# A change to a kernel

A Trainium2 kernel in raw Bass. Each change is traced through the code before it is run; then its result is given, and at the end why.

## The inputs

The reference program's inputs, by name, type and shape:

~~~text
x: float32 [3125, 128]
src: int32 [53125]
dst: int32 [53125]
edge_type_16: int32 [53125]
edge_type_32: int32 [53125]
L0_gnn_self_weight: float32 [128, 128]
L0_gnn_bases: float32 [2, 128, 128]
L0_gnn_base_weights: float32 [16, 2]
L1_gnn_basis: float32 [2, 4, 128, 128]
L1_gnn_comp: float32 [2, 32, 4]
L1_gnn_loop_w: float32 [2, 128, 128]
L1_gnn_bias: float32 [2, 128]
L2_gnn_W: float32 [128, 128]
L2_gnn_b: float32 [128]
L3_gnn_Wq: float32 [128, 128]
L3_gnn_bq: float32 [128]
L3_gnn_Wk: float32 [128, 128]
L3_gnn_bk: float32 [128]
L3_gnn_Wv: float32 [128, 128]
L3_gnn_bv: float32 [128]
~~~

## The kernel

This version passes the check below. Parts that the changes do not touch are left out, as marked.

~~~python
import math
from contextlib import ExitStack
import concourse.bass as bass
from concourse import mybir
F32 = mybir.dt.float32
BF16 = mybir.dt.bfloat16
I32 = mybir.dt.int32
ALU = mybir.AluOpType
ACT = mybir.ActivationFunctionType
AX_X = mybir.AxisListType.X
P = 128
N = 3125
E = 53125
D = 128
NT = 25
NP = NT * P
EC = 416
EP = EC * P
R16, R32 = 16, 32
NCO = 10
HEADS, HD = 8, 16
GR = 2
NG = EC // GR
# ... lines 24 to 31 stand in the diff
PB = 4
CSTEP = 8
NSTEP = EC // CSTEP
LEAD = 12
LOADS = 32
KB = 26
CB = EC // KB
QC = 4
NQ = EC // QC
# ... lines 41 to 57 stand in the diff
C_ID = 0
C_I = C_ID + P
C_REL = C_I + NSW
# ... lines 61 to 66 left out
C_W = C_LIM4 + NQ
# ... lines 68 to 95 left out
def bc(ap, axis, n):
    ap = ap.unsqueeze(axis)
    return ap.broadcast_to([*ap.shape[:axis], n, *ap.shape[axis + 1:]])
def program(nc, a, out):
    ctx = ExitStack()
    def sb(name, shape, dt=F32):
        return ctx.enter_context(nc.sbuf_tensor(name, shape, dt))
    def dram(name, shape, dt=F32):
        return nc.dram_tensor(name, shape, dt).ap()
    with ctx:
# ... lines 106 to 110 left out
        con = sb("con", [P, C_W])
        dst_s = sb("dst_s", [P, EC], I32)
        base4 = sb("base4", [P, NQ], I32)
# ... lines 114 to 128 stand in the diff
        return ctx.enter_context(nc.psum_tensor(name, shape, F32))
    def sem(name):
        return ctx.enter_context(nc.semaphore(name))
    ident = con[:, C_ID:C_ID + P]
# ... lines 133 to 140 left out
    b_rows = sb("b_rows", [1, 6 * D])
# ... lines 142 to 148 stand in the diff
    late_r = sb("late_r", [1, NG])
    npass_f = sb("npass_f", [1, 3])
    npass_i = sb("npass_i", [1, 1], I32)
    base_w = sb("base_w", [1, NG], I32)
    rel_0 = sb("rel_0", [P, EC])
    rel = sb("rel", [P, EC])
# ... lines 155 to 167 stand in the diff
    y = sb("y", [P, 2, D])
# ... lines 169 to 184 left out
    p_c = psum("p_c", [P, 512])
# ... lines 186 to 191 stand in the diff
    s_S, s_mm, s_added = sem("s_S"), sem("s_mm"), sem("s_added")
    s_pick, s_eq, s_cmm, s_cf = sem("s_pick"), sem("s_eq"), sem("s_cmm"), sem("s_cf")
    s_xtr, s_xtc, s_o, s_tanh = sem("s_xtr"), sem("s_xtc"), sem("s_o"), sem("s_tanh")
    s_y, s_bs, s_ba, s_std, s_rs, s_done = (sem(f"s_{k}") for k in ("y", "bs", "ba", "std", "rs", "done"))
    s_qkv, s_kv, s_st = sem("s_qkv"), sem("s_kv"), sem("s_st")
# ... lines 197 to 200 left out
    L = [
# ... lines 202 to 206 left out
        Layer(3, d["h"][3], "relu_res", 1, None, [w_lin[:]], None, b_rows[:, 2 * D:3 * D], None, XA, XB),
    ]
    END = NG + 20
    def tile_at(i):
# ... lines 211 to 216 stand in the diff
            eng.reg_add(turn, turn, 1)
            eng.sem_inc(s_end, 1)
            eng.wait_ge(s_go, eng.snap(turn, min_val=1, max_val=1000))
            eng.nop(nofuse=True)
    block = nc.Block()
    with block:
        @block.sync
        def _(sp):
# ... lines 225 to 238 left out
            sp.wait_ge(s_qz, 1)
# ... lines 240 to 245 stand in the diff
                            rows = slice(t * P, (t + 1) * P)
                            sp.wait_ge(s_kv, t + 1)
                            sp.dma_start(d["kv"][rows, :], kv_s[:, t % 3, :]).then_inc(s_kvst[t % 3], 16)
                            sp.wait_ge(s_q[4], t + 1)
                            sp.dma_start(d["q"][rows, :], q_s[:, t % 3].rearrange("p s d -> p (s d)")).then_inc(s_qst[t % 3], 16)
# ... lines 251 to 364 left out
        def _(act):
# ... lines 366 to 391 left out
            def deviation(l, t):
# ... lines 393 to 395 left out
                act.activation(std[:, t % 2, :], mv[:, t % 2, 1:2], ACT.Sqrt, bias=con[:, C_EPS:C_EPS + 1],
                               scale=1.0).then_inc(s_std, 1)
            def qkv_out(l, t):
                act.wait_ge(s_qkv, t + 1)
                if t >= 3:
                    act.wait_ge(s_kvst[t % 3], 16 * (t // 3))
# ... lines 402 to 407 stand in the diff
                            coef_out(s)
                        if l.self_term is not None and (t := tile_at(i + 1)) is not None:
                            copy_transposed(l, t)
                        if l.kind in ("tanh", "tanh_res") and (t := tile_at(i - 4)) is not None:
# ... lines 412 to 421 left out
        def _(dve):
# ... lines 423 to 481 left out
            def factors(l, g):
# ... lines 483 to 492 left out
                for k in range(GR):
                    c = c0 + k
                    last = dve.scalar_tensor_tensor(S[:, slot + k, 0:l.nb * W].rearrange("p (b w) -> p b w", w=W),
# ... lines 496 to 498 left out
            def add(l, g):
                if g % LOADS == 0:
                    n = min(LOADS, NG - g)
                    dve.load(base_regs[0:n], base_w[0:1, g:g + n])
                off = dve.snap(base_regs[g % LOADS], min_val=0, max_val=BMAX)
                if g > 0:
                    dve.wait_ge(s_added, g)
                dve.wait_ge(s_mm, g + 1)
                place = agg[:, 0:l.nb, bass.ds(off, W)]
                dve.tensor_tensor(place, place, p_g[:, g % PB, 0:l.nb * W].rearrange("p (b w) -> p b w", w=W),
                                  ALU.add).then_inc(s_added, 1)
            def residual(l, t):
# ... lines 511 to 515 left out
                if l.kind == "res":
                    dve.tensor_tensor(y[:, t % 2, :], p_o[:, 0:D], l.x_res[:, t, :], ALU.add).then_inc(s_y, 1)
                else:
                    dve.scalar_tensor_tensor(y[:, t % 2, :], p_o[:, 0:D], 0.0, l.x_res[:, t, :], ALU.max,
                                             ALU.add).then_inc(s_y, 1)
            def normalise(l, t):
# ... lines 522 to 527 stand in the diff
                    dve.wait_ge(s_kv, t + 1)
# ... lines 529 to 542 left out
            for l in L:
                dve.tensor_copy(rel[:], rel_0[:]).then_inc(s_lay, 1)
                dve.tensor_copy(base_w[:], base_b[0:1, :]).then_inc(s_lay, 1)
                dve.memset(agg[:, 0:l.nb, :], 0.0).then_inc(s_lay, 1)
# ... lines 547 to 552 stand in the diff
                            coef_eq(s)
# ... lines 554 to 583 left out
                    dve.wait_ge(s_end, dve.snap(turn, min_val=1, max_val=1000) * 4)
# ... lines 585 to 591 stand in the diff
        return ctx.enter_context(nc.psum_tensor(name, shape, F32))
    def sem(name):
# ... lines 594 to 619 stand in the diff
    ohn = sb("ohn", [P, 2, CB, QR * WA], BF16)
# ... lines 621 to 629 stand in the diff
    R2 = sb("R2", [1, 2, P])
    pen_b = sb("pen_b", [1, 2, 2, HEADS, CB + 1])
    RB = sb("RB", [1, HEADS, KB + 1])
    fut = sb("fut", [1, 2, HEADS, KB + 1])
    ic = sb("ic", [P, 2])
# ... lines 635 to 647 stand in the diff
    std = sb("std2", [P, 2, 1])
    rstd = sb("rstd2", [P, 2, 1])
    o_s = sb("o_s", [P, OR, D])
    p_oh = psum("p_oh", [P, QC * P])
    p_qe = psum("p_qe", [P, 2, QC * D])
    p_sT = psum("p_sT", [P, 512])
# ... lines 654 to 664 stand in the diff
        sem(f"a_{k}") for k in ("fb", "rows", "r0", "pen", "scan", "carry", "r2", "cols", "ic", "fb2", "m", "d"))
    s_ex, s_bk, s_ps, s_df, s_a1, s_al, s_rsc, s_s01, s_pv, s_mm, s_add = (
        sem(f"a_{k}") for k in ("ex", "bk", "ps", "df", "a1", "al", "rsc", "s01", "pv", "mm", "add"))
    s_z1, s_z2, s_ot, s_po, s_y, s_bs, s_ba, s_std, s_rs, s_done = (
        sem(f"a_{k}") for k in ("z1", "z2", "ot", "po", "y", "bs", "ba", "std", "rs", "done"))
    s_qw = [sem(f"s_qw{k}") for k in range(QRING)]
    s_os = [sem(f"s_os{k}") for k in range(OR)]
    per_sweep = range(s_lay.num, s_os[OR - 1].num + 1)
    def in_step(k):
        return [t for t in range(NT) if POST_AT[t] == k]
    def posted_before(k):
# ... lines 676 to 682 stand in the diff
            eng.reg_add(turn, turn, 1)
            eng.sem_inc(s_end, 1)
            eng.wait_ge(s_go, eng.snap(turn, min_val=1, max_val=1000))
            eng.nop(nofuse=True)
    def flat(ap):
        return ap.rearrange("p h c -> p (h c)")
    block = nc.Block()
# ... lines 690 to 703 stand in the diff
            regs = [sp.alloc_register(f"qoff{k}") for k in range(QRING)]
            def window(q):
# ... lines 706 to 710 left out
                sp.dma_start(QW[:, q % QRING, :], d["q"][bass.ds(off, WA), :].rearrange("n (s d) -> (n s) d", s=QR)).then_inc(s_qw[q % QRING], 16)
            def store(t):
                rows = min(N - t * P, P)
                sp.wait_ge(s_done, t + 1)
# ... lines 715 to 721 stand in the diff
                    for t in in_step(k - 1):
                        store(t)
                for k in range(OR):
                    sp.wait_ge(s_os[k], 16 * len(range(k, NT, OR)))
# ... lines 726 to 736 stand in the diff
                        pool.wait_ge(s_pv, (c - KRING) // QC + 2)
                    pool.indirect_dma_start(G[:, c % KRING, :], None, d["kv"],
                                            bass.IndirectOffsetOnAxis(ap=idx[:, c:c + 1], axis=0)
                                            ).then_inc(s_ar[c // QC % KQ], 16)
            passes(pool, ns, turn, body)
        @block.tensor
        def _(pe):
# ... lines 744 to 750 stand in the diff
                    pe.wait_ge(s_ohn, k + 1)
                if q > 0:
                    pe.wait_ge(s_ohc, q)
                for c in range(QC):
                    last = pe.matmul(p_oh[0:QR * WA, c * P:(c + 1) * P], ohn[:, k % 2, j * QC + c, :], idb[:],
                                     start=True, stop=True)
                last.then_inc(s_oh, 1)
            def queries(q):
                pe.wait_ge(s_ohc, q + 1)
                pe.wait_ge(s_qw[q % QRING], 16 * (q // QRING + 1))
                if q >= 2:
                    pe.wait_ge(s_prod, q - 1)
                for c in range(QC):
                    last = pe.matmul(p_qe[:, q % 2, c * D:(c + 1) * D], oht[:, q % QRING, c * P:(c + 1) * P],
                                     QW[:, q % QRING, :], start=True, stop=True)
# ... lines 766 to 773 stand in the diff
                pe.wait_ge(s_r2, k + 1)
                pe.matmul(p_sm[:, X_COL:X_COL + 1], R2[0:1, 0, :], one, start=True, stop=True)
                pe.matmul(p_sm[:, X_COL + 1:X_COL + 2], R2[0:1, 1, :], one, start=True,
                          stop=True).then_inc(s_cols, 1)
            def difference(k):
                pe.wait_ge(s_m, k + 1)
                pe.matmul(p_sm[:, X_DIF:X_DIF + 1], con[:, C_SL:C_SL + P], M[:, (k - 1) % 2, P - 1:P], start=True,
                          stop=False)
                pe.matmul(p_sm[:, X_DIF:X_DIF + 1], con[:, C_SF:C_SF + P], M[:, k % 2, 0:1], start=False,
                          stop=True).then_inc(s_df, 1)
# ... lines 784 to 790 stand in the diff
                pe.wait_ge(s_pv, q + 1)
                if j == 0:
                    pe.wait_ge(s_s01, k + 1)
                if q >= 2:
                    pe.wait_ge(s_add, q - 1)
                for c in range(QC):
# ... lines 797 to 803 stand in the diff
                pe.wait_ge(s_sc, k + 1)
# ... lines 805 to 855 stand in the diff
            def one_hot_copy(q):
                act.wait_ge(s_oh, q + 1)
                if q >= QRING:
                    act.wait_ge(s_qe, q - QRING + 1)
                act.activation(oht[:, q % QRING, :], p_oh[0:QR * WA, :], ACT.Copy).then_inc(s_ohc, 1)
# ... lines 861 to 869 left out
            def rows_ordered(k):
                act.wait_ge(s_scan, k + 1)
                act.activation(R2[0:1, 0].rearrange("p (c h) -> p h c", h=HEADS), R1[0:1, 0, :, 0:CB], ACT.Copy)
                act.activation(R2[0:1, 1].rearrange("p (c h) -> p h c", h=HEADS), R1[0:1, 1, :, 1:CB + 1],
                               ACT.Copy).then_inc(s_r2, 1)
            def columns_copy(k):
                act.wait_ge(s_cols, k + 1)
                act.activation(ic[:], p_sm[:, X_COL:X_COL + 2], ACT.Copy).then_inc(s_ic, 1)
            def weights(k):
                act.wait_ge(s_d, k + 1)
# ... lines 880 to 891 stand in the diff
            def deviation(t):
                act.wait_ge(s_ba, t + 1)
                if t >= 2:
                    act.wait_ge(s_rs, t - 1)
# ... lines 896 to 916 stand in the diff
                    if nxt:
                        one_hot_copy(4 * k + 6)
                        one_hot_copy(4 * k + 7)
# ... lines 920 to 958 stand in the diff
            add_regs = [dve.alloc_register(f"place{k}") for k in range(QRING)]
            first_reg = [dve.alloc_register(f"first{k}") for k in range(QRING)]
            def sweep_start():
                at = dve.snap(turn, min_val=0, max_val=NSW - 1)
                dve.tensor_copy(cur[:], tab[:, bass.ds(at, 1), :].rearrange("p a b -> p (a b)")).then_inc(s_lay, 1)
                dve.wait_ge(s_lay, 1)
# ... lines 965 to 980 stand in the diff
                dve.tensor_tensor(ohn[:, k % 2].rearrange("p c (w s) -> p c w s", s=QR), bc(bc(iota, 1, CB), 3, QR),
                                  bc(bc(rel[:, k * CB:(k + 1) * CB], 2, WA), 3, QR), ALU.is_equal).then_inc(s_ohn, 1)
            def products(q, landed):
                j, slot = q % 4, q * QC % KRING
                dve.wait_ge(s_qe, q + 1)
                dve.wait_ge(s_ar[q % KQ], landed[q % KQ >= NQ % KQ] + 16 * QC * (q // KQ + 1))
                dve.tensor_tensor(prod[:, j * QC:(j + 1) * QC, :], p_qe[:, q % 2].rearrange("p (c d) -> p c d", d=D),
                                  G[:, slot:slot + QC, 0:D], ALU.mult).then_inc(s_prod, 1)
            def head_sums(k):
                dve.wait_ge(s_prod, 4 * k + 4)
                for step, n in enumerate((64, 32, 16, 8)):
                    if step:
                        dve.wait_ge(s_tree, 4 * k + step)
                    dve.tensor_tensor(prod[:, :, 0:n], prod[:, :, 0:n], prod[:, :, n:2 * n], ALU.add).then_inc(s_tree, 1)
                dve.wait_ge(s_tree, 4 * k + 4)
                here = SC[:, k * CB:(k + 1) * CB, :]
                dve.tensor_tensor(here, here, prod[:, :, 0:HEADS], ALU.add).then_inc(s_sc, 1)
# ... lines 998 to 1005 left out
            def row_max(k):
# ... lines 1007 to 1015 left out
                last = dve.tensor_copy(RB[0:1, :, k], R1[0:1, 1, :, 0])
                if k + 1 < KB:
                    dve.tensor_copy(R0[0:1, 0, :, 0], R1[0:1, 0, :, CB])
                    last = dve.tensor_copy(R0[0:1, 1, :, CB], fut[0:1, 1, :, k + 2])
                last.then_inc(s_carry, 1)
            def segment_max(k):
                dve.wait_ge(s_ic, k + 1)
                scans(k, ic[:, 0:1], ic[:, 1:2]).then_inc(s_fb2, 1)
                dve.wait_ge(s_fb2, k + 1)
                dve.tensor_tensor(M[:, k % 2, :], FB[:, 0, :], FB[:, 1, :], ALU.max).then_inc(s_m, 1)
                dve.wait_ge(s_m, k + 1)
                dve.tensor_tensor(Dt[:], p_sT[:, 0:P], M[:, k % 2, :], ALU.subtract).then_inc(s_d, 1)
            def window_factors(k):
                if k > 0:
                    dve.wait_ge(s_mm, 4 * k)
                dve.tensor_tensor(S01[:], bc(iota, 1, CB), bc(rel[:, k * CB:(k + 1) * CB], 2, WA),
                                  ALU.is_equal).then_inc(s_s01, 1)
            def fade_log(k):
                dve.wait_ge(s_df, k)
                dve.tensor_scalar(al[:, 0:1], p_sm[:, X_DIF:X_DIF + 1], 0.0, cont[:, k:k + 1], ALU.min,
# ... lines 1036 to 1046 stand in the diff
                    dve.load(first_reg[0:n], base4[0:1, 4 * k:4 * (k + n):4])
                off = dve.snap(first_reg[(k - 1) % QRING], min_val=0, max_val=BMAX)
                dve.wait_ge(s_al, k)
                dve.wait_ge(s_add, 4 * k)
                place = agg[:, 0:2, bass.ds(off, 1)]
                dve.tensor_scalar(place, place, al[:, 1:2], None, ALU.mult).then_inc(s_rsc, 1)
            def add(q):
                k, j = q // 4, q % 4
                if q % QRING == 0:
                    dve.load(add_regs, base_w[0:1, q:q + QRING])
                off = dve.snap(add_regs[q % QRING], min_val=0, max_val=BMAX)
                if k > 0 and j == 0:
# ... lines 1059 to 1081 stand in the diff
                dve.bn_aggr(mv[:, t % 2, :], bn6[:, t % 2, :]).then_inc(s_ba, 1)
            def normalise(t):
# ... lines 1084 to 1088 left out
                dve.tensor_scalar(o_s[:, t % OR, :], y[:, t % 2, :], mv[:, t % 2, 0:1], rstd[:, t % 2, :], ALU.subtract,
                                  ALU.mult).then_inc(s_done, 1)
            with dve.Fori(0, ns):
                now_at = dve.snap(turn, min_val=0, max_val=1000)
# ... lines 1093 to 1138 stand in the diff
                dve.sem_clear(per_sweep)
                dve.sem_inc(s_go, 1)
def layout(i):
# ... lines 1142 to 1144 left out
    chunks = lambda v: f(v.reshape(EC, P).T)
    steps = lambda v: v.reshape(NSTEP, 4, 2, P).transpose(0, 2, 1, 3).reshape(NSTEP // 4, 4, 2, 512)
    src = edges(i["src"], 0)
    ends = edges(i["dst"], N).reshape(NG, GR * P)
    flat = np.concatenate([[-1], edges(i["dst"], PAD_DST), [-1]]).astype(np.int32)
# ... lines 1150 to 1193 left out
~~~

## The check

Each version is built for the chip and then run in the instruction-level simulator with its race detector on. The run must end, and the outputs must be finite and agree with the reference within bounds. A version can fail by a data race, a semaphore race, a deadlock, NaN or inf, wrong values, a read of memory that it has not written, or a refusal by the build. The simulator fills memory that was never written with NaN and refuses most reads of bytes that still belong to an earlier tile.

## Change 1, to the kernel above

~~~diff
--- before.py
+++ after.py
@@ -24,8 +24,6 @@
 W = 24
 BMAX = NP + 8
 AGW = BMAX + W
-AGA = BMAX + 40
-PRELUDE = 12
 GRING = 64
 GP = GRING // GR
 SRING = 4
@@ -41,17 +39,22 @@
 WA = 40
 QR = 3
 NSW = 164
-KRING = 56
+KRING = 64
 KQ = KRING // QC
 QRING = 8
 OR = 3
+AGA = BMAX + WA
+T_ROW = KB * (P + 1)
+T_FUT = T_ROW + KB * 2 * (CB + 1)
+T_TAB = T_FUT + HEADS * (KB + 1)
+T_W = T_TAB + NSW * 4
 def ready(t, size):
     share = min(1.0, P * (t + 1) / N)
     return min(EP // size, math.ceil((share * E + 5 * math.sqrt(E * share * (1 - share))) / size) + 1)
 READY = [ready(t, GR * P) for t in range(NT)]
 TILE_AT = {r: t for t, r in enumerate(READY)}
 READY4 = [ready(t, QC * P) for t in range(NT)]
-POST_AT = [math.ceil(r / 4) for r in READY4]
+POST_AT = [math.ceil(r / 4) + 1 for r in READY4]
 PAD_DST = 4095
 LOW = -1.0e30
 EPS = 1e-5
@@ -114,15 +117,24 @@
         n_f = sb("n_f", [P, 4])
         ns_i = sb("ns_i", [1, 1], I32)
         x3 = sb("x3", [P, NT, D])
+        idx = sb("idx", [P, EC], I32)
+        shared = sb("shared", [P, T_W])
+        cont = sb("cont", [P, KB])
         with ExitStack() as mid:
-            sum_layers(nc, mid, a, d, con, dst_s, base4, n_f, ns_i, x3)
-        attention(nc, ctx, a, out, d, con, dst_s, base4, n_f, ns_i, x3)
+            sum_layers(nc, mid, a, d, con, dst_s, base4, n_f, ns_i, x3, idx, shared, cont)
+        attention(nc, ctx, out, d, con, dst_s, base4, ns_i, x3, idx, shared, cont)
 class Layer:
     def __init__(self, n, table, kind, nb, f0, weights, self_term, bias, x_in, x_res, x_out):
         self.n, self.table, self.kind, self.nb, self.f0 = n, table, kind, nb, f0
         self.weights, self.self_term, self.bias = weights, self_term, bias
         self.x_in, self.x_res, self.x_out = x_in, x_res, x_out
-def sum_layers(nc, ctx, a, d, con, dst_s, base4, n_f, ns_i, x3):
+def tables(shared):
+    pen = shared[:, 0:T_ROW].rearrange("p (k e) -> p k e", k=KB)
+    pen_r = shared[0:1, T_ROW:T_FUT].rearrange("p (k b c) -> p k b c", k=KB, b=2)
+    pen_f = shared[0:1, T_FUT:T_TAB].rearrange("p (h k) -> p h k", h=HEADS)
+    tab = shared[:, T_TAB:T_W].rearrange("p (s f) -> p s f", f=4)
+    return pen, pen_r, pen_f, tab
+def sum_layers(nc, ctx, a, d, con, dst_s, base4, n_f, ns_i, x3, idx, shared, cont):
     def sb(name, shape, dt=F32):
         return ctx.enter_context(nc.sbuf_tensor(name, shape, dt))
     def psum(name, shape):
@@ -142,7 +154,6 @@
     wrel = sb("wrel", [P, 2 * NCO])
     wsplit = sb("wsplit", [P, 3, 2 * NCO], BF16)
     wrest = sb("wrest", [P, 2, 2 * NCO])
-    idx = sb("idx", [P, EC], I32)
     base_b = sb("base_b", [P, NG], I32)
     last_r = sb("last_r", [1, NG], I32)
     span_r = sb("span_r", [1, 2, NG], I32)
@@ -155,13 +166,24 @@
     typ_b = sb("typ_b", [NSTEP, 4, 512], BF16)
     pick_b = sb("pick_b", [NSTEP, NSTEP // 4 * P], BF16)
     oht = sb("oht", [P, 2, 512], BF16)
-    coef = sb("coef", [P, EC, NCO])
+    coef = shared[:, 0:EC * NCO].rearrange("p (c f) -> p c f", f=NCO)
+    pen, pen_r, pen_f, tab = tables(shared)
     XA = sb("XA", [P, NT, D])
     XB = x3
     H = sb("H", [P, NT, D])
     typ = H[0:NSTEP].rearrange("p t d -> p (t d)")[:, 0:4 * 512].bitcast(I32).rearrange("p (f e) -> p f e", f=4)
     pick = XB[0:NSTEP].rearrange("p t d -> p (t d)")[:, 0:NSTEP // 4 * P]
     agg = sb("agg", [P, 4, AGW])
+    spare = agg[:, 1:4, :].rearrange("p b n -> p (b n)")
+    dT = spare[:, 0:KB * (P + 2)].bitcast(I32).rearrange("p (k e) -> p k e", k=KB)
+    o_1 = KB * (P + 2)
+    ends = spare[0:1, o_1:o_1 + 2 * (EC + 1)].bitcast(I32).rearrange("p (b c) -> p b c", b=2)
+    o_2 = o_1 + 2 * (EC + 1)
+    eq_r = spare[0:1, o_2:o_2 + 2 * EC].rearrange("p (b c) -> p b c", b=2)
+    o_3 = o_2 + 2 * EC
+    later, back, width = (spare[:, o_3 + k * NSW:o_3 + (k + 1) * NSW] for k in range(3))
+    eq_f = sb("eq_f", [1, KB])
+    bends = sb("bends", [P, 2, KB], I32)
     G = sb("G", [P, GRING, D])
     S = sb("S", [P, SRING * GR, 4 * W])
     xt_s = sb("xt_s", [P, 2, D])
@@ -186,6 +208,7 @@
     s_idx, s_dst, s_typ, s_con, s_x, s_ww, s_b = (sem(f"s_{k}") for k in ("idx", "dst", "typ", "con", "x", "ww", "b"))
     s_prep, s_np, s_lay = sem("s_prep"), sem("s_np"), sem("s_lay")
     s_b4, s_n4, s_qz, s_qzd = sem("s_b4"), sem("s_n4"), sem("s_qz"), sem("s_qzd")
+    s_dT, s_rows, s_tab = sem("s_dT"), sem("s_rows"), sem("s_tab")
     s_end, s_go = sem("s_end"), sem("s_go")
     s_arr = [sem(f"s_arr{k}") for k in range(GP)]
     s_pass = sem("s_pass")
@@ -211,6 +234,12 @@
         return TILE_AT.get(i)
     def step_at(i):
         return i // 4 if i % 4 == 0 and 0 <= i // 4 < NSTEP else None
+    def load_dst(eng, chunks):
+        for c in chunks:
+            first = 0 if c < CB - 1 else 2
+            runs = a["flat"][first:EP + first].rearrange("(k x) -> k x", x=CB * P)
+            eng.dma_start(dT[c * HEADS:(c + 1) * HEADS],
+                          runs[:, c * P - first:(c + 1) * P + 2 - first].partition_broadcast(HEADS)).then_inc(s_dT, 16)
     def passes(eng, npass, turn, body):
         with eng.Fori(0, npass):
             body()
@@ -240,6 +269,11 @@
             sp.dma_start(d["q"][NP:, :], q_z[:]).then_inc(s_qzd, 16)
             sp.wait_ge(s_qzd, 16)
             for l in L:
+                if l.kind == "relu_res":
+                    load_dst(sp, range(0, CB, 2))
+                    sp.dma_start(ends[:, 0], a["clast"]).then_inc(s_rows, 16)
+                    sp.dma_start(ends[:, 1], a["cfirst"]).then_inc(s_rows, 16)
+                    sp.dma_start(bends[:], a["bends"].partition_broadcast(P)).then_inc(s_rows, 16)
                 def body(l=l):
                     if l.kind == "relu_res":
                         for t in range(NT):
@@ -402,6 +436,8 @@
                 act.activation(H[:, t, :], p_a[:, 0:D], ACT.Copy, scale=float(HD) ** -0.5)
                 act.activation(kv_s[:, t % 3, :], p_a[:, D:3 * D], ACT.Copy).then_inc(s_kv, 1)
             for l in L:
+                if l.kind == "relu_res":
+                    load_dst(act, range(1, CB, 2))
                 def body(l=l):
                     for i in range(-LEAD, END):
                         if l.n == 0 and (s := step_at(i + 6)) is not None:
@@ -522,6 +558,34 @@
                 dve.wait_ge(s_rs, t + 1)
                 dve.tensor_scalar(l.x_out[:, t, :], y[:, t % 2, :], mv[:, t % 2, 0:1], rstd[:, t % 2, :], ALU.subtract,
                                   ALU.mult).then_inc(s_done, 1)
+            def attention_tables():
+                n_w, sweeps = n_f[:, 2:3], con[:, C_I:C_I + NSW]
+                dve.tensor_scalar(later, sweeps, n_w, None, ALU.is_ge).then_inc(s_tab, 1)
+                dve.tensor_scalar(width, sweeps, float(WA), None, ALU.mult).then_inc(s_tab, 1)
+                dve.memset(shared[0:1, T_ROW:T_TAB], LOW).then_inc(s_tab, 1)
+                dve.wait_ge(s_tab, 2)
+                dve.tensor_scalar(back, later, n_w, -float(WA), ALU.mult, ALU.mult).then_inc(s_tab, 1)
+                dve.scalar_tensor_tensor(tab[:, :, 1], later, float(NP), width, ALU.mult, ALU.max)
+                dve.tensor_scalar(tab[:, :, 2], sweeps, n_w, None, ALU.not_equal)
+                dve.tensor_scalar(tab[:, :, 3], later, -1.0, -LOW, ALU.add, ALU.mult)
+                dve.wait_ge(s_tab, 4)
+                dve.scalar_tensor_tensor(tab[:, :, 0], width, 1.0, back, ALU.mult, ALU.add).then_inc(s_tab, 1)
+                dve.wait_ge(s_rows, 48)
+                dve.tensor_tensor(eq_r, ends[:, :, 0:EC], ends[:, :, 1:EC + 1], ALU.is_equal).then_inc(s_tab, 1)
+                dve.tensor_tensor(eq_f[:], ends[:, 1, 0:EC:CB], ends[:, 1, CB:EC + 1:CB], ALU.is_equal).then_inc(s_tab, 1)
+                dve.tensor_tensor(cont[:], bends[:, 0], bends[:, 1], ALU.is_equal).then_inc(s_tab, 1)
+                dve.wait_ge(s_tab, 7)
+                dve.tensor_scalar(pen_r[:, :, 0, 1:CB + 1], eq_r[:, 0].rearrange("p (k c) -> p k c", c=CB), -1.0, -LOW,
+                                  ALU.add, ALU.mult).then_inc(s_tab, 1)
+                dve.tensor_scalar(pen_r[:, :, 1, 0:CB], eq_r[:, 1].rearrange("p (k c) -> p k c", c=CB), -1.0, -LOW,
+                                  ALU.add, ALU.mult).then_inc(s_tab, 1)
+                dve.tensor_scalar(pen_f[:, :, 0:KB], bc(eq_f[:], 1, HEADS), -1.0, -LOW, ALU.add,
+                                  ALU.mult).then_inc(s_tab, 1)
+                dve.wait_ge(s_dT, 16 * CB)
+                dve.tensor_tensor(pen, dT[:, :, 0:P + 1], dT[:, :, 1:P + 2], ALU.is_equal).then_inc(s_tab, 1)
+                dve.wait_ge(s_tab, 12)
+                dve.tensor_scalar(pen, pen, -1.0, -LOW, ALU.add, ALU.mult).then_inc(s_tab, 1)
+                dve.wait_ge(s_tab, 13)
             def split(l, t, step):
                 r, row = q_r[:, t % 2], q_s[:, t % 3]
                 if step == 0:
@@ -547,6 +611,8 @@
                 dve.wait_ge(s_lay, 3 * (l.n + 1))
                 if l.n == 0:
                     dve.wait_ge(s_x, 16)
+                if l.kind == "relu_res":
+                    attention_tables()
                 with dve.Fori(0, npass):
                     for i in range(-LEAD, END):
                         if l.n == 0 and (s := step_at(i + 10)) is not None:
@@ -585,7 +651,7 @@
                     dve.nop(nofuse=True)
                     dve.sem_clear(per_pass)
                     dve.sem_inc(s_go, 1)
-def attention(nc, ctx, a, out, d, con, dst_s, base4, n_f, ns_i, x3):
+def attention(nc, ctx, out, d, con, dst_s, base4, ns_i, x3, idx, shared, cont):
     def sb(name, shape, dt=F32):
         return ctx.enter_context(nc.sbuf_tensor(name, shape, dt))
     def psum(name, shape):
@@ -594,26 +660,13 @@
         return ctx.enter_context(nc.semaphore(name))
     ident = con[:, C_ID:C_ID + P]
     iota = con[:, C_I:C_I + WA]
-    sweeps = con[:, C_I:C_I + NSW]
     one = con[0:1, C_ONE:C_ONE + 1]
-    idx = sb("idx2", [P, EC], I32)
+    pen, pen_r, pen_f, tab = tables(shared)
     G = sb("G2", [P, KRING, 2 * D])
     agg = sb("agg2", [P, 2, AGA])
-    dT = agg[:].rearrange("p b n -> p (b n)")[:, 0:KB * (P + 2)].bitcast(I32).rearrange("p (k e) -> p k e", k=KB)
-    pen = sb("pen", [P, KB, P + 1])
-    eq_f = sb("eq_f", [1, KB])
-    pen_r = sb("pen_r", [1, KB, 2, CB + 1])
-    pen_f = sb("pen_f", [1, HEADS, KB + 1])
-    bends = sb("bends", [P, 2, KB], I32)
-    cont = sb("cont", [P, KB])
-    tab = sb("tab", [P, NSW, 4])
-    later = sb("later", [P, NSW])
-    back = sb("back", [P, NSW])
-    width = sb("width", [P, NSW])
     cur = sb("cur", [P, 4])
     q_off = sb("q_off", [1, NQ], I32)
     base_w = sb("base_w2", [1, NQ], I32)
-    rel_0 = sb("rel_02", [P, EC])
     rel = sb("rel2", [P, EC])
     idb = sb("idb", [P, P], BF16)
     SC = sb("SC", [P, EC, HEADS])
@@ -621,9 +674,6 @@
     oht = sb("oht2", [QR * WA, QRING, QC * P], BF16)
     QW = sb("QW", [QR * WA, QRING, D], BF16)
     prod = sb("prod", [P, CB, D])
-    rows_2 = prod[0:1].rearrange("p c d -> p (c d)")
-    ends = rows_2[:, 0:2 * (EC + 1)].bitcast(I32).rearrange("p (b c) -> p b c", b=2)
-    eq_r = rows_2[:, 2 * (EC + 1):2 * (EC + 1) + 2 * EC].rearrange("p (b c) -> p b c", b=2)
     FB = sb("FB", [P, 2, P])
     R0 = sb("R0", [1, 2, HEADS, CB + 1])
     R1 = sb("R1", [1, 2, HEADS, CB + 1])
@@ -635,13 +685,13 @@
     M = sb("M", [P, 2, P])
     Dt = sb("Dt", [P, P])
     pT = sb("pT", [P, P])
-    ps = sb("ps", [P, CB, D])
+    ps = sb("ps", [P, 2, CB, HEADS])
     al = sb("al", [P, 2])
     S01 = sb("S01", [P, CB, WA])
     PV = sb("PV", [P, 2, QC, D])
-    zt = sb("zt", [P, 2, P])
-    zr = sb("zr", [P, 2, P])
-    ot = sb("ot", [P, 2, P])
+    zt = sb("zt", [P, 2, HEADS])
+    zr = sb("zr", [P, 2, HEADS])
+    ot = sb("ot", [P, 2, D])
     y = sb("y2", [P, 2, D])
     bn6 = sb("bn62", [P, 2, 6])
     mv = sb("mv2", [P, 2, 2])
@@ -654,11 +704,11 @@
     p_sm = psum("p_sm", [P, 512])
     p_bk = psum("p_bk", [P, 512])
     p_w = psum("p_w", [P, 2, 512])
-    X_COL, X_DIF, X_OUT = 256, 258, 384
-    s_idx, s_pre, s_pp, s_tab = sem("s_idx2"), sem("s_pre"), sem("s_pp"), sem("s_tab")
+    X_COL, X_DIF, X_OUT = 256, 258, 128
+    s_pp = sem("s_pp")
     s_end, s_go = sem("s_end2"), sem("s_go2")
     s_ar = [sem(f"s_ar{k}") for k in range(KQ)]
-    s_lay = sem("s_lay2")
+    s_lay, s_keep = sem("s_lay2"), sem("s_keep")
     s_ohn, s_oh, s_ohc, s_qe, s_prod, s_tree, s_sc, s_sT = (
         sem(f"a_{k}") for k in ("ohn", "oh", "ohc", "qe", "prod", "tree", "sc", "sT"))
     s_fb, s_rows, s_r0, s_pen, s_scan, s_carry, s_r2, s_cols, s_ic, s_fb2, s_m, s_d = (
@@ -676,7 +726,7 @@
         return sum(POST_AT[t] < k for t in range(NT))
     def batch(k):
         return 0 <= k < KB
-    STEPS = range(-1, KB + 2)
+    STEPS = range(-1, KB + 3)
     def passes(eng, ns, turn, body):
         with eng.Fori(0, ns):
             body()
@@ -690,14 +740,6 @@
     with block:
         @block.sync
         def _(sp):
-            for c in range(CB):
-                first = 0 if c < CB - 1 else 2
-                runs = a["flat"][first:EP + first].rearrange("(k x) -> k x", x=CB * P)
-                sp.dma_start(dT[c * HEADS:(c + 1) * HEADS],
-                             runs[:, c * P - first:(c + 1) * P + 2 - first].partition_broadcast(HEADS)).then_inc(s_pre, 16)
-            sp.dma_start(ends[:, 0], a["clast"]).then_inc(s_pre, 16)
-            sp.dma_start(ends[:, 1], a["cfirst"]).then_inc(s_pre, 16)
-            sp.dma_start(bends[:], a["bends"].partition_broadcast(P)).then_inc(s_pre, 16)
             turn = sp.alloc_register("turn2_sp")
             sp.reg_mov(turn, 0)
             ns = sp.value_load(ns_i[0:1, 0:1], min_val=1, max_val=NSW)
@@ -715,7 +757,7 @@
                 sp.dma_start(out[t * P:t * P + rows, :], o_s[0:rows, t % OR, :]).then_inc(s_os[t % OR], 16)
             def body():
                 sp.wait_ge(s_lay, 2)
-                for k in range(-2, KB + 2):
+                for k in range(-2, KB + 3):
                     if batch(k + 2):
                         for j in range(4):
                             window((k + 2) * 4 + j)
@@ -726,11 +768,9 @@
             passes(sp, ns, turn, body)
         @block.gpsimd
         def _(pool):
-            pool.dma_start(idx[:], a["src"]).then_inc(s_idx, 16)
             turn = pool.alloc_register("turn2_pool")
             pool.reg_mov(turn, 0)
             ns = pool.value_load(ns_i[0:1, 0:1], min_val=1, max_val=NSW)
-            pool.wait_ge(s_idx, 16)
             def body():
                 for c in range(EC):
                     if c >= KRING and c % (2 * QC) == 0:
@@ -744,7 +784,10 @@
             turn = pe.alloc_register("turn2_pe")
             pe.reg_mov(turn, 0)
             ns = pe.value_load(ns_i[0:1, 0:1], min_val=1, max_val=NSW)
-            pe.wait_ge(s_pp, PRELUDE)
+            pe.wait_ge(s_pp, 3)
+            for j in range(2):
+                pe.matmul(p_w[:, j, :], SC[0:1, 0:CB, :].rearrange("p c h -> p (c h)"),
+                          SC[0:1, 0:4 * CB, :].rearrange("p c h -> p (c h)"), start=True, stop=True)
             def one_hot_rows(q):
                 k, j = q // 4, q % 4
                 if j == 0:
@@ -766,8 +809,6 @@
                 last.then_inc(s_qe, 1)
             def rows(k):
                 pe.wait_ge(s_fb, k + 1)
-                if (n := posted_before(k + 1)) > 0:
-                    pe.wait_ge(s_y, n)
                 pe.matmul(p_sm[0:1, 0:P], FB[:, 0, P - 1:P], ident, start=True, stop=True)
                 pe.matmul(p_sm[0:1, P:2 * P], FB[:, 1, 0:1], ident, start=True, stop=True).then_inc(s_rows, 1)
             def columns(k):
@@ -784,7 +825,9 @@
             def weights_back(k):
                 pe.wait_ge(s_ex, k + 1)
                 if k > 0:
-                    pe.wait_ge(s_ps, 4 * k)
+                    pe.wait_ge(s_ps, k)
+                if (n := posted_before(k + 1)) > 0:
+                    pe.wait_ge(s_ot, n)
                 pe.transpose(p_bk[:, 0:P], pT[:], ident).then_inc(s_bk, 1)
             def window_sums(q):
                 k, j = q // 4, q % 4
@@ -797,7 +840,7 @@
                     pe.matmul(p_w[:, q % 2, 0:WA], PV[:, q % 2, c, :], S01[:, j * QC + c, :], start=(c == 0),
                               stop=(c == QC - 1))
                 for c in range(QC):
-                    last = pe.matmul(p_w[:, q % 2, WA:2 * WA], ps[:, j * QC + c, :],
+                    last = pe.matmul(p_w[0:HEADS, q % 2, WA:2 * WA], ps[:, k % 2, j * QC + c, :],
                                      S01[:, j * QC + c, :], start=(c == 0), stop=(c == QC - 1))
                 last.then_inc(s_mm, 1)
             def scores_t(k):
@@ -805,51 +848,56 @@
                 pe.transpose(p_sT[:, 0:P], SC[:, k * CB:(k + 1) * CB, :].rearrange("p c h -> p (c h)"),
                              ident).then_inc(s_sT, 1)
             def output_t(t):
-                pe.wait_ge(s_ot, t + 1)
-                if t > 0:
-                    pe.wait_ge(s_y, t)
-                pe.transpose(p_sm[:, X_OUT:X_OUT + P], ot[:, t % 2, :], ident).then_inc(s_po, 1)
+                at = X_OUT + t % 2 * (P + HEADS)
+                nodes = slice(t * P, (t + 1) * P)
+                pe.wait_ge(s_add, 4 * (POST_AT[t] - 1))
+                pe.wait_ge(s_ps, min(POST_AT[t], KB))
+                if t >= 2:
+                    pe.wait_ge(s_ot, t - 1)
+                pe.transpose(p_bk[:, at:at + P], agg[:, 0, nodes], ident)
+                pe.matmul(p_bk[:, at + P:at + P + HEADS], agg[0:HEADS, 1, nodes], con[0:HEADS, C_ID:C_ID + HEADS],
+                          start=True, stop=True).then_inc(s_po, 1)
             def body():
                 for k in STEPS:
-                    now, old, nxt = batch(k), batch(k - 1), batch(k + 1)
+                    now, mid, old, nxt = batch(k), batch(k - 1), batch(k - 2), batch(k + 1)
+                    if old:
+                        window_sums(4 * k - 8)
+                        window_sums(4 * k - 7)
+                    if mid:
+                        scores_t(k - 1)
                     if now:
                         queries(4 * k)
                         queries(4 * k + 1)
+                    if mid:
+                        rows(k - 1)
+                    if old:
+                        window_sums(4 * k - 6)
+                    if mid:
+                        columns(k - 1)
+                    if now:
+                        queries(4 * k + 2)
                     if nxt:
                         one_hot_rows(4 * k + 4)
                     if old:
-                        rows(k - 1)
+                        window_sums(4 * k - 5)
                     if nxt:
                         one_hot_rows(4 * k + 5)
-                    if old:
-                        columns(k - 1)
-                    if now:
-                        queries(4 * k + 2)
-                    if old:
+                    if mid:
                         weights_back(k - 1)
                         if k > 1:
                             difference(k - 1)
-                    if nxt:
-                        one_hot_rows(4 * k + 6)
-                    if old:
-                        window_sums(4 * k - 4)
-                        window_sums(4 * k - 3)
                     if now:
                         queries(4 * k + 3)
                     if nxt:
+                        one_hot_rows(4 * k + 6)
                         one_hot_rows(4 * k + 7)
-                    if old:
-                        window_sums(4 * k - 2)
-                        window_sums(4 * k - 1)
-                    if now:
-                        scores_t(k)
                     for t in in_step(k):
                         output_t(t)
             passes(pe, ns, turn, body)
         @block.scalar
         def _(act):
             act.preload_act_table(ACT.Exp)
-            act.wait_ge(s_pp, PRELUDE)
+            act.wait_ge(s_pp, 3)
             turn = act.alloc_register("turn2_act")
             act.reg_mov(turn, 0)
             ns = act.value_load(ns_i[0:1, 0:1], min_val=1, max_val=NSW)
@@ -880,12 +928,9 @@
                 act.activation(pT[:], Dt[:], ACT.Exp).then_inc(s_ex, 1)
             def weights_copy(k):
                 act.wait_ge(s_bk, k + 1)
-                for j in range(4):
-                    if k > 0:
-                        act.wait_ge(s_mm, 4 * k - 3 + j)
-                    act.activation(ps[:, j * QC:(j + 1) * QC, :].rearrange("p c (d h) -> p c d h", h=HEADS),
-                                   bc(p_bk[:, j * QC * HEADS:(j + 1) * QC * HEADS].rearrange("p (c h) -> p c h", c=QC),
-                                      2, HD), ACT.Copy).then_inc(s_ps, 1)
+                if k >= 2:
+                    act.wait_ge(s_mm, 4 * (k - 1))
+                act.activation(ps[:, k % 2].rearrange("p c h -> p (c h)"), p_bk[:, 0:P], ACT.Copy).then_inc(s_ps, 1)
             def fade(k):
                 act.wait_ge(s_a1, k)
                 act.activation(al[:, 1:2], al[:, 0:1], ACT.Exp).then_inc(s_al, 1)
@@ -896,21 +941,24 @@
                 act.activation(std[:, t % 2, :], mv[:, t % 2, 1:2], ACT.Sqrt, bias=con[:, C_EPS:C_EPS + 1],
                                scale=1.0).then_inc(s_std, 1)
             def body():
+                act.wait_ge(s_lay, 1)
+                act.activation(agg[:], agg[:], ACT.Copy, scale=cur[:, 2:3]).then_inc(s_keep, 1)
                 for k in STEPS:
-                    old, nxt = batch(k - 1), batch(k + 1)
-                    if nxt:
-                        one_hot_copy(4 * k + 4)
-                    if old:
+                    mid, nxt = batch(k - 1), batch(k + 1)
+                    if mid:
                         penalties(k - 1)
                         rows_copy(k - 1)
+                        rows_ordered(k - 1)
+                        columns_copy(k - 1)
                     for t in in_step(k - 1):
                         deviation(t)
                     if nxt:
+                        one_hot_copy(4 * k + 4)
+                    if mid:
+                        weights(k - 1)
+                    if nxt:
                         one_hot_copy(4 * k + 5)
-                    if old:
-                        rows_ordered(k - 1)
-                        columns_copy(k - 1)
-                        weights(k - 1)
+                    if mid:
                         weights_copy(k - 1)
                         if k > 1:
                             fade(k - 1)
@@ -920,39 +968,11 @@
             passes(act, ns, turn, body)
         @block.vector
         def _(dve):
-            n_w = n_f[:, 2:3]
-            dve.tensor_copy(idb[:], ident).then_inc(s_pp, 1)
-            dve.tensor_scalar(later[:], sweeps, n_w, None, ALU.is_ge).then_inc(s_tab, 1)
-            dve.tensor_scalar(width[:], sweeps, float(WA), None, ALU.mult).then_inc(s_tab, 1)
-            dve.wait_ge(s_tab, 2)
-            dve.tensor_scalar(back[:], later[:], n_w, -float(WA), ALU.mult, ALU.mult).then_inc(s_tab, 1)
-            dve.scalar_tensor_tensor(tab[:, :, 1], later[:], float(NP), width[:], ALU.mult, ALU.max)
-            dve.tensor_scalar(tab[:, :, 2], sweeps, n_w, None, ALU.not_equal)
-            dve.tensor_scalar(tab[:, :, 3], later[:], -1.0, -LOW, ALU.add, ALU.mult)
-            dve.wait_ge(s_tab, 3)
-            dve.scalar_tensor_tensor(tab[:, :, 0], width[:], 1.0, back[:], ALU.mult, ALU.add).then_inc(s_tab, 1)
-            dve.tensor_tensor(rel_0[:].rearrange("p (q c) -> p q c", c=QC),
-                              dst_s[:].rearrange("p (q c) -> p q c", c=QC), bc(base4[:], 2, QC), ALU.subtract)
-            dve.memset(SC[:], 0.0)
-            dve.memset(RB[:], LOW)
-            dve.memset(pen_r[:], LOW).then_inc(s_pp, 1)
-            dve.memset(pen_f[:], LOW).then_inc(s_pp, 1)
-            dve.wait_ge(s_pre, 16 * (CB + 3))
-            dve.tensor_tensor(pen[:], dT[:, :, 0:P + 1], dT[:, :, 1:P + 2], ALU.is_equal).then_inc(s_pp, 1)
-            dve.tensor_tensor(eq_r[:], ends[:, :, 0:EC], ends[:, :, 1:EC + 1], ALU.is_equal).then_inc(s_pp, 1)
-            dve.tensor_tensor(eq_f[:], ends[:, 1, 0:EC:CB], ends[:, 1, CB:EC + 1:CB], ALU.is_equal).then_inc(s_pp, 1)
-            dve.tensor_tensor(cont[:], bends[:, 0], bends[:, 1], ALU.is_equal).then_inc(s_pp, 1)
-            dve.wait_ge(s_pp, 4)
-            dve.tensor_scalar(pen[:], pen[:], -1.0, -LOW, ALU.add, ALU.mult).then_inc(s_pp, 1)
+            dve.tensor_copy(idb[:], ident)
             dve.memset(agg[:], 0.0).then_inc(s_pp, 1)
-            dve.wait_ge(s_pp, 7)
-            dve.tensor_scalar(pen_r[:, :, 0, 1:CB + 1], eq_r[:, 0].rearrange("p (k c) -> p k c", c=CB), -1.0, -LOW,
-                              ALU.add, ALU.mult).then_inc(s_pp, 1)
-            dve.tensor_scalar(pen_r[:, :, 1, 0:CB], eq_r[:, 1].rearrange("p (k c) -> p k c", c=CB), -1.0, -LOW,
-                              ALU.add, ALU.mult).then_inc(s_pp, 1)
-            dve.tensor_scalar(pen_f[:, :, 0:KB], bc(eq_f[:], 1, HEADS), -1.0, -LOW, ALU.add, ALU.mult).then_inc(s_pp, 1)
-            dve.wait_ge(s_pp, PRELUDE)
-            dve.wait_ge(s_tab, 4)
+            dve.memset(RB[:], LOW).then_inc(s_pp, 1)
+            dve.memset(SC[:], 0.0).then_inc(s_pp, 1)
+            dve.wait_ge(s_pp, 3)
             turn = dve.alloc_register("turn2_dve")
             dve.reg_mov(turn, 0)
             ns = dve.value_load(ns_i[0:1, 0:1], min_val=1, max_val=NSW)
@@ -965,16 +985,17 @@
                 dve.tensor_scalar(q_off[:], base4[0:1, :], cur[0:1, 1:2], float(NP), ALU.add, ALU.min).then_inc(s_lay, 1)
                 dve.tensor_scalar(base_w[:], base4[0:1, :], cur[0:1, 0:1], float(BMAX), ALU.add,
                                   ALU.min).then_inc(s_lay, 1)
-                dve.tensor_scalar(rel[:], rel_0[:], cur[:, 0:1], None, ALU.subtract).then_inc(s_lay, 1)
-                dve.tensor_tensor_scan(flat(fut[0:1, 0])[:, ::-1], flat(pen_f[:])[:, ::-1], flat(RB[:])[:, ::-1], LOW,
+                dve.scalar_tensor_tensor(rel[:].rearrange("p (q c) -> p q c", c=QC),
+                                         dst_s[:].rearrange("p (q c) -> p q c", c=QC), cur[:, 0:1],
+                                         bc(base4[:], 2, QC), ALU.subtract, ALU.subtract).then_inc(s_lay, 1)
+                dve.tensor_tensor_scan(flat(fut[0:1, 0])[:, ::-1], flat(pen_f)[:, ::-1], flat(RB[:])[:, ::-1], LOW,
                                        ALU.add, ALU.max).then_inc(s_lay, 1)
-                dve.tensor_scalar(agg[:], agg[:], cur[:, 2:3], None, ALU.mult).then_inc(s_lay, 1)
                 dve.memset(R0[0:1, 0, :, 0], LOW).then_inc(s_lay, 1)
                 dve.wait_ge(s_lay, 5)
                 dve.tensor_scalar(fut[:, 1], fut[:, 0], cur[0:1, 3:4], None, ALU.add).then_inc(s_lay, 1)
+                dve.wait_ge(s_lay, 7)
+                dve.tensor_copy(R0[0:1, 1, :, CB], fut[0:1, 1, :, 1]).then_inc(s_lay, 1)
                 dve.wait_ge(s_lay, 8)
-                dve.tensor_copy(R0[0:1, 1, :, CB], fut[0:1, 1, :, 1]).then_inc(s_lay, 1)
-                dve.wait_ge(s_lay, 9)
             def one_hots(k):
                 if k >= 2:
                     dve.wait_ge(s_oh, 4 * (k - 1))
@@ -1036,11 +1057,12 @@
                                   ALU.mult).then_inc(s_a1, 1)
             def values(q):
                 k, j, slot = q // 4, q % 4, q * QC % KRING
-                dve.wait_ge(s_ps, q + 1)
+                dve.wait_ge(s_ps, k + 1)
                 if q >= 2:
                     dve.wait_ge(s_mm, q - 1)
-                dve.tensor_tensor(PV[:, q % 2], G[:, slot:slot + QC, D:2 * D], ps[:, j * QC:(j + 1) * QC, :],
-                                  ALU.mult).then_inc(s_pv, 1)
+                dve.tensor_tensor(PV[:, q % 2].rearrange("p c (d h) -> p c d h", h=HEADS),
+                                  G[:, slot:slot + QC, D:2 * D].rearrange("p c (d h) -> p c d h", h=HEADS),
+                                  bc(ps[:, k % 2, j * QC:(j + 1) * QC, :], 2, HD), ALU.mult).then_inc(s_pv, 1)
             def rescale(k):
                 if (k - 1) % QRING == 0:
                     n = min(QRING, KB - k)
@@ -1059,23 +1081,24 @@
                     dve.wait_ge(s_rsc, k)
                 if q > 0:
                     dve.wait_ge(s_add, q)
+                else:
+                    dve.wait_ge(s_keep, 1)
                 dve.wait_ge(s_mm, q + 1)
                 place = agg[:, 0:2, bass.ds(off, WA)]
                 dve.tensor_tensor(place, place, p_w[:, q % 2, 0:2 * WA].rearrange("p (b w) -> p b w", w=WA),
                                   ALU.add).then_inc(s_add, 1)
             def outputs(t):
-                nodes = slice(t * P, (t + 1) * P)
-                dve.wait_ge(s_add, 4 * POST_AT[t])
-                dve.tensor_scalar(zt[:, t % 2, :], agg[:, 1, nodes], 1e-30, None, ALU.max).then_inc(s_z1, 1)
+                at = X_OUT + t % 2 * (P + HEADS)
+                heads = lambda ap: ap.rearrange("p (d h) -> p d h", h=HEADS)
+                dve.wait_ge(s_po, t + 1)
+                dve.tensor_scalar(zt[:, t % 2, :], p_bk[:, at + P:at + P + HEADS], 1e-30, None, ALU.max).then_inc(s_z1, 1)
                 dve.wait_ge(s_z1, t + 1)
                 dve.reciprocal(zr[:, t % 2, :], zt[:, t % 2, :]).then_inc(s_z2, 1)
                 dve.wait_ge(s_z2, t + 1)
-                if t >= 2:
-                    dve.wait_ge(s_po, t - 1)
-                dve.tensor_tensor(ot[:, t % 2, :], agg[:, 0, nodes], zr[:, t % 2, :], ALU.mult).then_inc(s_ot, 1)
-            def residual(t):
-                dve.wait_ge(s_po, t + 1)
-                dve.tensor_tensor(y[:, t % 2, :], p_sm[:, X_OUT:X_OUT + P], x3[:, t, :], ALU.add).then_inc(s_y, 1)
+                dve.tensor_tensor(heads(ot[:, t % 2, :]), heads(p_bk[:, at:at + P]), bc(zr[:, t % 2, :], 1, HD),
+                                  ALU.mult).then_inc(s_ot, 1)
+                dve.wait_ge(s_ot, t + 1)
+                dve.tensor_tensor(y[:, t % 2, :], ot[:, t % 2, :], x3[:, t, :], ALU.add).then_inc(s_y, 1)
                 dve.wait_ge(s_y, t + 1)
                 dve.bn_stats(bn6[:, t % 2, :], y[:, t % 2, :]).then_inc(s_bs, 1)
                 dve.wait_ge(s_bs, t + 1)
@@ -1093,46 +1116,46 @@
                 landed = [now_at * (16 * QC * len(range(k, NQ, KQ))) for k in (0, KQ - 1)]
                 sweep_start()
                 for k in STEPS:
-                    now, old, nxt = batch(k), batch(k - 1), batch(k + 1)
+                    now, mid, old, nxt = batch(k), batch(k - 1), batch(k - 2), batch(k + 1)
+                    if mid:
+                        products(4 * k - 1, landed)
+                        head_sums(k - 1)
                     if old:
+                        values(4 * k - 6)
+                        if k > 2:
+                            rescale(k - 2)
+                        add(4 * k - 8)
+                    if mid:
                         chunk_max(k - 1)
+                    if now:
+                        products(4 * k, landed)
+                    for t in in_step(k - 1):
+                        outputs(t)
+                    if mid:
+                        row_max(k - 1)
                     if nxt:
                         one_hots(k + 1)
-                    for t in in_step(k - 1):
-                        residual(t)
+                    if old:
+                        add(4 * k - 7)
+                        values(4 * k - 5)
                     if now:
-                        products(4 * k, landed)
+                        products(4 * k + 1, landed)
+                    if mid:
+                        segment_max(k - 1)
                     if old:
-                        row_max(k - 1)
+                        add(4 * k - 6)
                     for t in in_step(k - 1):
                         normalise(t)
+                    if now:
+                        products(4 * k + 2, landed)
                     if old:
-                        segment_max(k - 1)
+                        add(4 * k - 5)
+                    if mid:
                         window_factors(k - 1)
                         if k > 1:
                             fade_log(k - 1)
-                    if now:
-                        products(4 * k + 1, landed)
-                    if old:
                         values(4 * k - 4)
                         values(4 * k - 3)
-                    if now:
-                        products(4 * k + 2, landed)
-                    if old:
-                        values(4 * k - 2)
-                        values(4 * k - 1)
-                        if k > 1:
-                            rescale(k - 1)
-                        add(4 * k - 4)
-                        add(4 * k - 3)
-                    if now:
-                        products(4 * k + 3, landed)
-                        head_sums(k)
-                    if old:
-                        add(4 * k - 2)
-                        add(4 * k - 1)
-                    for t in in_step(k):
-                        outputs(t)
                 dve.reg_add(turn, turn, 1)
                 dve.wait_ge(s_end, dve.snap(turn, min_val=1, max_val=1000) * 4)
                 dve.nop(nofuse=True)
~~~

### Trace

1. Hunks in order.
   - Constants: `KRING` 64 (so `KQ` 16), `AGA = BMAX + WA`, table offsets, `POST_AT` one later.
   - Outer scope: `idx`, `shared`, `cont` allocated for both blocks.
   - `sum_layers`: `coef` is a view of `shared`; `dT`, `ends`, `eq_r`, `later`, `back`, `width` are views of `agg[:, 1:4]`; semaphores `s_dT`, `s_rows`, `s_tab`; loads on SP and ACT; `attention_tables` on DVE.
   - `attention` buffers: `ps [P, 2, CB, HEADS]`, small `zt`/`zr`, `X_OUT` 128, `s_keep`, `STEPS` to `KB + 2`, prelude of 3.
   - PE: zeroing of `p_w`, 8-row window sums, `output_t` straight from `agg` into `p_bk`, new step order.
   - ACT: scaling of `agg`, single `weights_copy`, new order.
   - DVE: shorter prelude, `rel` in one instruction, `values` by broadcast, `outputs` from `p_bk`, new order.

2. Do the shared views clash? `T_ROW` = 26*129 = 3354, `T_FUT` = 3354+884 = 4238, `T_TAB` = 4238+216 = 4454, `T_W` = 5110, above 416*10 = 4160. `coef` is produced under `l.n == 0`, and layer 3 is built with `f0` None and `nb` 1. Spare holds 3*3232 = 9696 words; the views end at 3380+834+832+492 = 5538. Layer 3 touches `agg[:, 0:l.nb]` with `nb` 1. SP and ACT issue the loads only after layer 2's `wait_ge(s_go, ...)`, which follows DVE's `s_end` wait. Layer 2's use of `agg` is over by then. The factor lines that select `coef` are partly left out; the printed arguments agree with this.

3. `attention_tables` counts. `later` 1, `width` 2, memset 3, `back` 4, `tab[..0]` 5, `eq_r` 6, `eq_f` 7, `cont` 8, `pen_r` 9 and 10, `pen_f` 11, `pen` 12, final `pen` 13. The wait for 2 covers `later` and `width`; 4 covers `back`; 7 covers both equality rows; 12 covers the raw `pen`. `s_rows` gets 3*16 = 48, and `s_dT` 16*16 = 256, the full sums. Each wait is for the whole total, so the shared-semaphore hazard in the Trainium skill's DMA page does not arise.

4. Space. Attention buffers: `G2` 65536, `agg2` 2*3248*4 = 25984, `SC` 13312, `ohn` 7680, `oht` 8192, `prod` 8192; the rest of the block is some 27 KB, so about 156 KB. The outer `x3`, `idx`, `dst_s`, `base4`, `shared`, `cont` add 37 KB. `con` is left out in part; nothing printed brings this near 208 KiB.

5. Sweep start. `cur` 1, `q_off` 2, `base_w` 3, `rel` 4, scan 5, memset 6, `fut[:, 1]` 7, `R0` 8. SP waits 2, which covers `q_off`. ACT's in-place copy of `agg` waits 1, so `cur` is written; `add(0)` waits `s_keep` 1. `s_keep` follows `s_lay` in allocation, so `per_sweep` clears it, and ACT is then held at `s_go`. Closed.

6. The ring. For c = 64 Pool waits `s_pv` 2: quads 0 and 1 are consumed, chunks 0 to 7, as overwritten. In step k `products(4k+2)` needs chunk group 16k+8, which needs `s_pv` ≥ 4k-12; `values(4k-5)` has been issued. `landed`: 104 quads over 16 semaphores gives 7 for index 0 to 7 and 6 for 8 to 15; `q % KQ >= 8` picks the second. Closed.

7. Does the new step order deadlock? Middle step k = 10. PE: `window_sums(32)`, `(33)` need `s_pv` 33 and 34, given by `values(32)`, `values(33)` at the end of DVE's step 9. `scores_t(9)` needs `head_sums(9)`, at the start of DVE's step 10. `queries(41)` needs `s_prod` 40, `products(39)`. `window_sums(34)` needs `values(34)` and `s_add` 33 from `add(32)`. `queries(42)` needs `products(40)`. `window_sums(35)` needs `values(35)` and `add(33)`. `weights_back(9)` needs `s_ex`, after `segment_max(9)`. `values(36)` then needs `s_ps` 10. Every provider precedes without a cycle. `window_factors(9)` waits `s_mm` 36, so `S01` is free. `ps[k % 2]` waits `s_mm` 4(k-1). Closed.

8. Rows 8 to 127 of `p_w[.., WA:2*WA]`: who writes them? The two K = 1 matmuls from zeroed `SC`, after `s_pp` 3. Later `start=True` clears bits and leaves data, as the PSUM page of the Trainium skill states, so DVE reads zeros. Closed.

9. `output_t` reads `agg` on PE while DVE goes on to `rescale(k-1)` and `add(4k-4)`. With POST = ceil(r/4)+1 these quads are at or past r, where windows start beyond the tile's nodes, by the bound in `ready`. Disjoint bytes.

10. `p_bk` is now one bank with three users: PE (`weights_back`, `output_t`), ACT (`weights_copy`) and DVE (`outputs`). ACT against `output_t`: `wait_ge(s_ps, min(POST_AT[t], KB))` closes it. DVE against the next `weights_back`: `wait_ge(s_ot, posted_before(k + 1))` closes it. DVE against the next `output_t`: its `s_ot` wait is `if t >= 2: pe.wait_ge(s_ot, t - 1)`, which by itself leaves one output unread. That is safe by columns (128 to 263, 264 to 399) but not by bank. Is another order present? When tiles fall in different steps, `weights_back` in between supplies it.

11. Do two tiles share a step? Each tile adds 2176/512 = 4.25 quads. t = 0: 4.70, r = 6, POST 3. t = 6: 30.77, r = 32, POST 9. t = 7: 35.06, r = 37, POST 11. t = 22: 98.28, r = 100, POST 26. t = 23: 102.29, r = 103+1 = 104, POST 27. t = 24: share 1, 103.76, 105 capped to 104, POST 27. So `in_step(27)` is [23, 24].

12. Step 27 by hand. No `weights_back` exists (`batch(26)` is false). `output_t(23)` waits `s_add` 104, `s_ps` 26, `s_ot` 22. Tile 22's DVE read precedes `add(103)` in DVE order, so it is over. PE writes columns 264 to 399 and raises `s_po` to 24. `output_t(24)` waits `s_add` 104, `s_ps` 26, `s_ot` 23; the last was met by tile 22. PE at once transposes into columns 128 to 255. Meanwhile DVE, idle after `add(103)`, enters step 28 and `outputs(23)` passes `wait_ge(s_po, 24)`, reading `p_bk[:, at+P:...]` and then `p_bk[:, at:at+P]`. Nothing orders those reads with PE's write of tile 24: same bank, same four quadrants, two engines. The PSUM page says this collides whatever the columns. The removed `if t > 0: pe.wait_ge(s_y, t)` had serialised exactly this pair.

13. End of loop: DVE, ACT and SP reach step 28, so tiles 23 and 24 are normalised and stored. No hang there.

14. Weighing. The build, counts, deadlock and values checks found nothing. One fault stands: tiles 23 and 24 share step 27, and PE writes `p_bk` for 24 while DVE reads it for 23. All waits of PE's write are met by then, so an overlap is likely. The forecast is a PSUM bank conflict; the residual doubt is whether the detector goes by bank or by bytes.

Verdict before the run: it fails with a data race (chance of passing: 30 in 100).

### Result

The version failed with a data race.

~~~text
PsumBankConflict: PSUM bank conflict (core 0): DVE READ(p_bk) and the earlier PE WRITE(p_bk) both use PSUM bank 5, partitions 0-31, and nothing orders them: the earlier instruction is PE instruction #4836 and engine DVE is only synchronized with PE instructions through #4835.
Prior Instruction I-29102 :  PE Matmult wait:S[a_ot]>=23 out=[dt.float32@p_bk_set+128:[[512, 128], [1, 128]]] in=[dt.float32@con_set:[[990, 128], [1, 128]], dt.float32@agg2_set+3072:[[6496, 128], [1, 128]]] start_tensor_calc=True stop_tensor_calc=True is_transpose=True tile_size=(128, 128) tile_position=(0, 0) 
Current Instruction I-33146 : DVE TensorScalarPtr wait:S[a_po]>=24 out=[dt.float32@zt_set+8:[[16, 128], [1, 8]]] in=[dt.float32@p_bk_set+392:[[512, 128], [1, 8]], 0.000000000000000000000000000001] op0=AluOpType.max reverse0=False op1=AluOpType.bypass reverse1=False apply_transpose=False is_tensor_scalar_addr=False is_scalar_tensor_tensor=False is_tensor_tensor_scan=False negate_second_output=False  update:S[a_z1]++1
~~~

## Trying a fix

Step 12 of the trace found this: the PE transpose with `a_ot>=23` at `p_bk` column 128 is tile 24, and the DVE read with `a_po>=24` at column 392 is `outputs(23)`. The repair must finish that read before PE writes bank 5 again, so `output_t(t)` waits `s_ot` for t.

~~~diff
--- before.py
+++ after.py
@@ -853,6 +853,6 @@
                 pe.wait_ge(s_add, 4 * (POST_AT[t] - 1))
                 pe.wait_ge(s_ps, min(POST_AT[t], KB))
-                if t >= 2:
-                    pe.wait_ge(s_ot, t - 1)
+                if t > 0:
+                    pe.wait_ge(s_ot, t)
                 pe.transpose(p_bk[:, at:at + P], agg[:, 0, nodes], ident)
                 pe.matmul(p_bk[:, at + P:at + P + HEADS], agg[0:HEADS, 1, nodes], con[0:HEADS, C_ID:C_ID + HEADS],
~~~

`s_ot` at t means that both DVE reads of tile t - 1 are over, so tile 24 is written only after `outputs(23)`. The new risk is a deadlock: `outputs(23)` needs only `s_po` 24, and the window sums that DVE needs in step 27 precede both transposes. For tiles in different steps nothing later on PE is needed either. The remaining doubt is the end of the sweep and the values, which the stopped run never reached. Chance of passing: 86 in 100.

The patched version passed the check.

The patched version passed, which confirms that a wait for tile t - 1 closes the conflict without a deadlock; it was not run on a chip. The patch cures the fault. Up to step 26 `weights_back` already gave this order, and tile 23, in step 27, had it from its wait for `s_add` 104, since `outputs(22)` comes before `add(103)` on DVE. So only tile 24 gains a new order: its transpose can no longer overlap DVE's reads of tile 23. The two column halves of `p_bk` stay, though they no longer hold two unread tiles. The printed code shows no other place to mend.

## Why change 1 failed

The rule goes by bank and quadrant: two engines may not be in one bank × quadrant at once, even at disjoint columns. Both the message and the Trainium skill's PSUM page give it. The kernel before the change was protected by `if t > 0: pe.wait_ge(s_y, t)`.

A chip would be harmed when the accesses overlap: the PSUM page reports `PSUM_COLLISION`, with colliding reads mostly wrong. Not run on a chip.

The trace in hindsight. The forecast was right; steps 10 to 12 decided it. The last sentence of step 10 is too wide: tiles 22 and 23 fall in steps 26 and 27, and no `weights_back` lies between them. What orders that pair is the wait for `s_add` 104, as step 12 finds. Step 4 holds on a recount: the printed small buffers add up to 27,344 bytes per partition, and the whole attention block to 156,240. The result settles step 14's doubt: the detector goes by bank and partitions, not by bytes. The pass of the patched version agrees with step 7's finding of no deadlock. Step 2 rests partly on left-out factor lines, and step 9 on the five-deviation estimate in `ready`, not a guarantee.

To carry over. When a change moves results into a PSUM bank that is double-buffered by columns, and drops a per-tile wait, check that every write is ordered, by its own wait or through a chain of others, after the other engine's last read of that bank in the same quadrants, not just of those columns. Look first at steps that handle two tiles and at the last steps, where an instruction whose wait gave the order may be missing.
